# A change to a kernel

A Trainium2 kernel in raw Bass. Each change is traced through the code before it is run; then its result is given, and at the end why.

## The kernel

This version passes the check below. Parts that the changes do not touch are left out, as marked.

~~~python
from contextlib import ExitStack
import concourse.bass as bass
from concourse import mybir
ALU = mybir.AluOpType
ACT = mybir.ActivationFunctionType
F32 = mybir.dt.float32
I32 = mybir.dt.int32
AX_X = mybir.AxisListType.X
ds = bass.ds
P = 128
D = 64
T = 8
GE = P * T
W = 48
RING = 3
NP = 125
BLK = 5
CN = NP * BLK
BC = BLK * D
FAR = -20000.0
def steps(eng, count, unroll, body):
    assert count % unroll == 0
    for slot in range(unroll):
        body(slot, slot)
    with eng.Fori(1, count // unroll) as turn:
        for slot in range(unroll):
            body(turn * unroll + slot, slot)
def wait_step(eng, sem, g, each=1):
    if not isinstance(g, int) or g >= 0:
        eng.wait_ge(sem, (g + 1) * each)
def build(nc, x, src, dst, edge_attr, edge_weight, w1, b1, w2, b2, u1, c1, u2, c2, out):
    N = x.shape[0]
    E = src.shape[0]
    NB = N // NP
    CHUNKS = NB // BLK
    FULL = E // GE
    GROUPS = FULL + 1
    OVERLAP = FULL * GE - (E - GE)
    HALF_A = GROUPS - 97
    HALF = (HALF_A, GROUPS - HALF_A)
    PARAMETERS = 11
    WINDOWS = -(-N // W)
    assert N == NB * NP and NB == CHUNKS * BLK and CHUNKS % 2 == 0 and FULL % RING == 0
    table1 = nc.dram_tensor("table1", (N, D), F32, kind="Internal").ap()
    table2 = nc.dram_tensor("table2", (N, D), F32, kind="Internal").ap()
    with ExitStack() as ctx:
        def sb(name, shape, dt=F32):
            return ctx.enter_context(nc.sbuf_tensor(name, shape, dt))
        def psum(name, shape):
            return ctx.enter_context(nc.psum_tensor(name, shape, F32))
        def sem(name):
            return ctx.enter_context(nc.semaphore(name))
        x_all = sb("x_all", [NP, NB * D])
        cent = sb("cent", [NP, NB * D])
        row_sum = sb("row_sum", [NP, NB])
        mean = sb("mean", [NP, NB])
        var = sb("var", [NP, NB])
        std = sb("std", [NP, NB])
        rstd = sb("rstd", [NP, NB])
        h_stage = sb("h_stage", [NP, 2, BC])
        row_stage = sb("row_stage", [NP, 2, BC])
        node_cols = sb("node_cols", [P, N])
        hT = node_cols[0:D + 1, :]
        sq = node_cols[0:NP, 0:NB * D]
        acc1 = sb("acc1", [D + 1, N + W])
        late = sb("late", [P, N + W])
        acc2 = late[0:D, :]
        t_stage = sb("t_stage", [D, 2, CN])
        early = late[:, 0:6 * GE].rearrange("g (k h e) -> g k h e", k=3, h=2)
        wgt_g = early[:, 0]
        dst_i = early[:, 1].bitcast(I32)
        src_i = early[:, 2].bitcast(I32)
        key_g = sb("key_g", [P, GE])
        hi = sb("hi", [P, 2])
        lo = sb("lo", [P, 2])
        base = sb("base", [P, 2])
        bad = sb("bad", [P, 2])
        above = sb("above", [P, 2])
        bad_all = sb("bad_all", [P, 1])
        fast_f = sb("fast_f", [P, 1])
        fast_i = sb("fast_i", [P, 1], I32)
        base_row = sb("base_row", [1, GROUPS], I32)
        rel = sb("rel", [P, GROUPS, T])
        idx = sb("idx", [P, GROUPS + RING, T], I32)
        wgt = sb("wgt", [P, GROUPS, T])
        idx_ring = sb("idx_ring", [P, RING, T], I32)
        ea_ring = sb("ea_ring", [P, RING, T * D])
        eaT = sb("eaT", [P, RING, T // 2, P])
        rows = sb("rows", [P, RING, T, D])
        pre = sb("pre", [P, RING, T, D])
        hid = sb("hid", [P, RING, T, D + 1])
        hot = sb("hot", [P, RING, T, W])
        key_now = sb("key_now", [P, RING, T])
        ident = sb("ident", [P, P])
        ones = sb("ones", [P, P])
        iota = sb("iota", [P, W])
# ... lines 97 to 107 left out
        pair = [psum(f"pair{i}", [P, 2, 512]) for i in range(4)]
        def wide(slot):
            return pair[slot][0:D, :, :].rearrange("f b n -> f (b n)")[:, 0:BLK * P].rearrange(
                "f (b n) -> f b n", n=P)
# ... lines 112 to 116 left out
        wgt_loaded = sem("wgt_loaded")
        par_loaded = sem("par_loaded")
        consts_set = sem("consts_set")
        pool_step = sem("pool_step")
        pe_held = sem("pe_held")
        pool_held = sem("pool_held")
        ones_set = sem("ones_set")
        key_made = sem("key_made")
        key_turned = sem("key_turned")
        key_kept = sem("key_kept")
        range_made = sem("range_made")
        bad_made = sem("bad_made")
        bad_summed = sem("bad_summed")
        fast_made = sem("fast_made")
# ... lines 131 to 148 left out
        t1_made = sem("t1_made")
        t1_staged = sem("t1_staged")
        t1_stored = [sem(f"t1_stored{s}") for s in range(2)]
        acc2_set = sem("acc2_set")
        c2_added = sem("c2_added")
        idx_ready = sem("idx_ready")
        gathered = [sem(f"gathered{s}") for s in range(RING)]
# ... lines 156 to 164 left out
        acc_added = sem("acc_added")
        turn_made = sem("turn_made")
        group_done = sem("group_done")
        above_made = sem("above_made")
        bad_counted = sem("bad_counted")
# ... lines 170 to 178 left out
        x1_made = sem("x1_made")
        h2_staged = sem("h2_staged")
        t2_stored = [sem(f"t2_stored{s}") for s in range(2)]
        a_staged = sem("a_staged")
        a_turned = sem("a_turned")
        out_staged = sem("out_staged")
        out_stored = [sem(f"out_stored{s}") for s in range(2)]
        def blocks(dram, c):
            return dram[ds(c * CN, CN), :].rearrange("(b p) f -> p b f", p=NP)
        def chunked(t, c):
            return t[:, ds(c * BC, BC)]
        def by_block(ap):
            return ap.rearrange("p (b f) -> p b f", f=D)
        def spread(ap, n):
            return ap.rearrange("p (b o) -> p b o", o=1).to_broadcast([ap.shape[0], ap.shape[1], n])
        def group_rows(dram, h):
            g0, n = (0, HALF[0]) if h == 0 else (HALF[0], HALF[1] - 1)
            return dram[g0 * GE:(g0 + n) * GE].rearrange("(g e) -> g e", e=GE), n
        def edge_row(g):
            return E - GE if isinstance(g, int) and g == FULL else g * GE
        def gathered_wait(eng, g, slot, before):
            turns = -(-(before - slot) // RING) if before else 0
            if isinstance(g, int):
                eng.wait_ge(gathered[slot], (g // RING + 1 + turns) * 16 * T)
            else:
                eng.wait_ge(gathered[slot], ((g - slot) // RING + 1 + turns) * 16 * T)
        block = ctx.enter_context(nc.Block())
        @block.sync
        def _(sp):
            sp.dma_start(by_block(x_all[:, :]), x.rearrange("(b p) f -> p b f", p=NP)).then_inc(x_loaded, 16)
            def load_groups(tile, dram, loaded):
                for h in range(2):
                    source, n = group_rows(dram, h)
                    sp.dma_start(tile[0:n, h, :], source).then_inc(loaded, 16)
                n = HALF[1] - 1
                sp.dma_start(tile[n:n + 1, 1, :],
                             dram[E - GE:E].rearrange("(o e) -> o e", o=1)).then_inc(loaded, 16)
            load_groups(src_i, src, src_loaded)
            load_groups(dst_i, dst, dst_loaded)
            load_groups(wgt_g, edge_weight, wgt_loaded)
            def load_ea(g, slot):
                wait_step(sp, ea_turned, g - RING)
                rows_of = edge_attr[ds(edge_row(g), GE), :].rearrange("(p t) f -> p (t f)", t=T)
                sp.dma_start(ea_ring[:, slot, :], rows_of).then_inc(ea_loaded[slot], 16)
# ... lines 223 to 228 left out
            def store_t2(c, slot):
                wait_step(sp, h2_staged, c)
                sp.dma_start(blocks(table2, c), by_block(h_stage[:, slot, :])).then_inc(t2_stored[slot], 16)
            steps(sp, CHUNKS, 2, store_t2)
            def store_out(c, slot):
                wait_step(sp, out_staged, c)
                sp.dma_start(blocks(out, c), by_block(row_stage[:, slot, :])).then_inc(out_stored[slot], 16)
            steps(sp, CHUNKS, 2, store_out)
            for s in range(2):
                sp.wait_ge(t1_stored[s], 16 * CHUNKS // 2)
                sp.wait_ge(t2_stored[s], 16 * CHUNKS // 2)
                sp.wait_ge(out_stored[s], 16 * CHUNKS // 2)
        @block.gpsimd
        def _(pool):
# ... lines 243 to 252 left out
            for to, of in ((w1a[:, :], w1[0:D, :]), (w1b2[0:D, 0:D], w1[D:2 * D, :]),
# ... lines 254 to 257 left out
                           (b1_bc[:, :], b1.rearrange("(o f) -> o f", o=1).to_broadcast([NP, D])),
                           (c2_bc[:, :], c2.rearrange("(o f) -> o f", o=1).to_broadcast([NP, D]))):
                pool.dma_start(to, of).then_inc(par_loaded, 16)
            pool.memset(hid[:, :, :, D:D + 1], 1.0).then_inc(consts_set, 1)
            pool.memset(idx[:, GROUPS:, :], 0).then_inc(consts_set, 1)
            pool.memset(acc1[:, :], 0.0).then_inc(consts_set, 1)
            def gather(table, g, slot, used, before, refills):
                wait_step(pool, idx_ready, g + refills)
                wait_step(pool, used, g - RING + before)
                pool.sem_inc(pool_held, 1)
                for t in range(T):
                    pool.indirect_dma_start(
                        out=rows[:, slot, t, :], out_offset=None, in_=table,
                        in_offset=bass.IndirectOffsetOnAxis(ap=idx_ring[:, slot, t:t + 1], axis=0),
                    ).then_inc(gathered[slot], 16)
# ... lines 273 to 277 left out
            gather(table1, FULL, 0, pre_made, 0, 0)
            pool.wait_ge(pre_made, GROUPS)
            for s in range(2):
                pool.wait_ge(t2_stored[s], 16 * CHUNKS // 2)
            steps(pool, FULL, RING, lambda g, slot: gather(table2, g, slot, group_done, GROUPS, GROUPS + RING))
            gather(table2, FULL, 0, group_done, GROUPS, GROUPS + RING)
        @block.scalar
        def _(act):
            def layer_norm(n):
                act.wait_ge(ln_cent, n)
                act.activation(sq[:, :], cent[:, :], ACT.Square).then_inc(ln_sq, 1)
                act.wait_ge(ln_var, n)
                act.activation(std[:, :], var[:, :], ACT.Sqrt, bias=eps[0:NP, :], scale=1.0 / D).then_inc(ln_std, 1)
                act.wait_ge(ln_norm, n)
            def refill_idx(g, slot):
                act.copy(idx_ring[:, slot, :], idx[:, ds(g, 1), :].rearrange("p o t -> p (o t)")
                         if not isinstance(g, int) else idx[:, g, :]).then_inc(idx_ready, 1)
# ... lines 295 to 302 left out
                act.copy(t_stage[:, slot, :].rearrange("f (b n) -> f b n", n=NP),
                         wide(slot)[:, :, 0:NP]).then_inc(hT_staged, 1)
            steps(act, CHUNKS, 2, stage_h)
            act.wait_ge(consts_set, 8)
            act.wait_ge(key_kept, 4)
            for s in range(RING):
                refill_idx(s, s)
# ... lines 310 to 331 left out
            for s in range(RING):
                refill_idx(s, s)
            def pass2(g, slot):
                wait_step(act, group_done, g + GROUPS)
                refill_idx(g + RING, slot)
            steps(act, FULL, RING, pass2)
            act.wait_ge(turn_made, 2)
            def stage_a(c, slot):
                wait_step(act, a_turned, c - 2)
                act.copy(t_stage[:, slot, :], acc2[:, ds(c * CN, CN)]).then_inc(a_staged, 1)
            steps(act, CHUNKS, 2, stage_a)
        @block.tensor
        def _(pe):
# ... lines 345 to 349 left out
            pe.wait_ge(w2_kept, 1)
            pe.matmul(pair[3][0:D + 1, 1, 0:D], w2bT[:, :], u1b[:, :], start=True, stop=True).then_inc(w2u_made, 1)
            pe.wait_ge(w2u_kept, 1)
            def turn(k):
                h = k % 2
                n = HALF[h]
                if k < 4:
                    pe.wait_ge(key_made, k + 1)
                for q in range(2):
                    if 2 * k + q >= 2:
                        pe.wait_ge(key_kept, 2 * k + q - 1)
                    for t in range(4):
                        source = (key_g if k < 4 else wgt_g[:, h, :])[0:n, :].rearrange("g (p t) -> g t p", t=T)[:, 4 * q + t, :]
                        last = pe.transpose(pair[3][:, q, t * P:t * P + n], source, ident[0:n, 0:n])
                    last.then_inc(key_turned, 1)
            for k in range(2):
                turn(k)
            def chunk1(c, slot):
# ... lines 368 to 376 left out
                for b in range(BLK):
                    last = pe.matmul(tall(slot)[:, b * D:(b + 1) * D], t_stage[:, slot, b * NP:(b + 1) * NP],
                                     w1a[:, :], start=True, stop=True)
                last.then_inc(t1_made, 1)
            steps(pe, CHUNKS, 2, chunk1)
            pe.wait_ge(key_kept, 4)
            pe.wait_ge(bad_made, 2)
            pe.matmul(pair[3][:, 0, 0:2], ones[:, :], bad[:, :], start=True, stop=True).then_inc(bad_summed, 1)
            for h in range(2):
                pe.wait_ge(range_made, 3 * 2 + 1 + h)
                pe.transpose(pair[3][0:1, 1, h * P:h * P + HALF[h]], base[0:HALF[h], h:h + 1],
                             ident[0:HALF[h], 0:HALF[h]]).then_inc(base_turned, 1)
            pe.wait_ge(base_made, 1)
            for k in range(2, 4):
                turn(k)
            pe.wait_ge(wgt_loaded, 48)
            for k in range(4, 6):
                turn(k)
            pe.wait_ge(key_kept, 12)
            pe.wait_ge(consts_set, 8)
            pe.wait_ge(fast_made, 2)
            fast = pe.value_load(fast_i[0:1, 0:1], min_val=0, max_val=1)
            def products(g, slot):
                pe.wait_ge(ea_loaded[slot], g // RING * 16 + 16) if isinstance(g, int) else \
                    pe.wait_ge(ea_loaded[slot], (g - slot) // RING * 16 + 16)
                wait_step(pe, eaT_kept, g - RING)
                for a in range(T // 2):
                    last = pe.transpose(pair[slot][:, 0, a * P:(a + 1) * P],
                                        ea_ring[:, slot, a * P:(a + 1) * P], ident[:, :])
                last.then_inc(ea_turned, 1)
                wait_step(pe, eaT_kept, g)
                wait_step(pe, pre_made, g - RING)
                for a in range(T // 2):
                    last = pe.matmul(pair[slot][:, 1, a * P:(a + 1) * P], eaT[:, slot, a, :], w1b2[:, :],
                                     start=True, stop=True)
                last.then_inc(q_made, 1)
            def segment(lhs, slot, bank, m):
                for t in range(T):
                    last = pe.matmul(pair[3][0:m, bank, 0:W], lhs[:, slot, t, 0:m], hot[:, slot, t, :],
                                     start=(t == 0), stop=(t == T - 1))
                return last
            def fast1(g, slot):
                products(g, slot)
                wait_step(pe, hot_made, g)
                wait_step(pe, hid_made, g)
                wait_step(pe, acc_added, g - 1)
                segment(hid, slot, 0, D + 1).then_inc(group_done, 1)
            def fast2(g, slot):
                wait_step(pe, hot_weighed, g)
                gathered_wait(pe, g, slot, GROUPS)
                wait_step(pe, acc_added, g + GROUPS - 1)
                segment(rows, slot, 0, D).then_inc(group_done, 1)
            def slow1(g, slot):
                products(g, slot)
                wait_step(pe, hid_made, g)
                windows(lambda: segment(hid, slot, 0, D + 1), whot_made, g, g)
            def slow2(g, slot):
                gathered_wait(pe, g, slot, GROUPS)
                windows(lambda: segment(rows, slot, 0, D), whot_weighed, g, g + GROUPS)
# ... lines 436 to 450 left out
            def chunk2(c, slot):
# ... lines 452 to 462 left out
                for b in range(BLK):
                    last = pe.matmul(tall(slot)[:, b * D:(b + 1) * D], t_stage[:, slot, b * NP:(b + 1) * NP],
                                     u2_s[:, :], start=True, stop=True)
                last.then_inc(up_made, 1)
            steps(pe, CHUNKS, 2, chunk2)
            with pe.If(fast > 0):
                steps(pe, FULL, RING, fast2)
                fast2(FULL, 0)
            with pe.Else():
                steps(pe, FULL, RING, slow2)
                slow2(FULL, 0)
# ... lines 474 to 483 left out
        def _(dve):
            def layer_norm(n):
                xv, cv = by_block(x_all[:, :]), by_block(cent[:, :])
                dve.tensor_reduce(row_sum[:, :], xv, AX_X, ALU.add).then_inc(ln_sum, 1)
                dve.wait_ge(ln_sum, n)
                dve.tensor_scalar(mean[:, :], row_sum[:, :], 1.0 / D, None, ALU.mult).then_inc(ln_mean, 1)
                dve.wait_ge(ln_mean, n)
                dve.tensor_tensor(cv, xv, spread(mean[:, :], D), ALU.subtract).then_inc(ln_cent, 1)
                dve.wait_ge(ln_sq, n)
                dve.tensor_reduce(var[:, :], by_block(sq[:, :]), AX_X, ALU.add).then_inc(ln_var, 1)
                dve.wait_ge(ln_std, n)
                dve.reciprocal(rstd[:, :], std[:, :]).then_inc(ln_rstd, 1)
                dve.wait_ge(ln_rstd, n)
                dve.tensor_tensor(cv, cv, spread(rstd[:, :], D), ALU.mult).then_inc(ln_norm, 1)
            dve.wait_ge(consts_set, 8)
            dve.wait_ge(x_loaded, 16)
            layer_norm(1)
            dve.wait_ge(w2_turned, 1)
            dve.tensor_copy(w2bT[:, :], pair[3][0:D, 0, 0:D + 1]).then_inc(w2_kept, 1)
            dve.wait_ge(w2u_made, 1)
            dve.tensor_copy(w2u[:, :], pair[3][0:D + 1, 1, 0:D]).then_inc(w2u_kept, 1)
            def keep(k, to):
                h = k % 2
                g0, n = h * HALF[0], HALF[h]
                for q in range(2):
                    dve.wait_ge(key_turned, 2 * k + q + 1)
                    dve.tensor_copy(to[:, g0:g0 + n, 4 * q:4 * q + 4].rearrange("p g t -> p t g"),
                                    pair[3][:, q, :].rearrange("p (t g) -> p t g", g=P)[:, :, 0:n]).then_inc(key_kept, 1)
# ... lines 512 to 540 left out
            for h in range(2):
                n = HALF[h]
                dve.scalar_tensor_tensor(out=bad[0:n, h:h + 1], in0=lo[0:n, h:h + 1], scalar=base[0:n, h:h + 1],
                                         in1=above[0:n, h:h + 1], op0=ALU.is_lt, op1=ALU.add).then_inc(bad_made, 1)
            dve.wait_ge(bad_summed, 1)
            dve.tensor_reduce(bad_all[:, :], pair[3][:, 0, 0:2], AX_X, ALU.add).then_inc(bad_counted, 1)
            dve.wait_ge(bad_counted, 1)
            dve.tensor_scalar(fast_f[:, :], bad_all[:, :], 0.5, None, ALU.is_lt).then_inc(fast_made, 1)
            dve.wait_ge(fast_made, 1)
            dve.tensor_copy(fast_i[:, :], fast_f[:, :]).then_inc(fast_made, 1)
            for h in range(2):
                dve.tensor_tensor(base[0:HALF[h], h:h + 1], base[0:HALF[h], h:h + 1], fast_f[0:HALF[h], :],
# ... lines 553 to 558 left out
            for k in range(2, 4):
                n = HALF[k - 2]
                dve.wait_ge(key_turned, 2 * k)
                made = dve.tensor_scalar(key_g[0:n, :], dst_i[0:n, k - 2, :], base[0:n, k - 2:k - 1], None, ALU.subtract)
                if k == 3:
                    made.then_inc(last_made, 1)
                    dve.wait_ge(last_made, 1)
                    dve.memset(key_g[n - 1:n, 0:OVERLAP], FAR).then_inc(key_made, 1)
                else:
                    made.then_inc(key_made, 1)
                keep(k, rel)
            dve.wait_ge(wgt_loaded, 48)
            for k in range(4, 6):
                keep(k, wgt)
            dve.memset(acc2, 0.0).then_inc(acc2_set, 1)
            dve.tensor_tensor(by_block(x_all[:, :]), by_block(x_all[:, :]),
                              c2_bc[:, :].rearrange("p (o f) -> p o f", o=1).to_broadcast([NP, NB, D]),
                              ALU.add).then_inc(c2_added, 1)
            dve.wait_ge(base_made, 1)
            dve.wait_ge(fast_made, 2)
            dve.wait_ge(consts_set, 8)
            dve.wait_ge(acc2_set, 1)
            fast = dve.value_load(fast_i[0:1, 0:1], min_val=0, max_val=1)
            iota_bc = iota[:, :].rearrange("p (o w) -> p o w", o=1).to_broadcast([P, T, W])
            def over_window(ap):
                return ap.rearrange("p (t o) -> p t o", o=1).to_broadcast([P, T, W])
            def at_group(table, g):
                return table[:, g, :] if isinstance(g, int) else table[:, ds(g, 1), :].rearrange("p o t -> p (o t)")
# ... lines 587 to 592 left out
            def accumulate(acc, m, start, n, done):
                to = acc[:, ds(start, W)]
                dve.tensor_tensor(to, to, pair[3][0:m, 0, 0:W], ALU.add).then_inc(done, 1)
            def fast1(g, slot):
# ... lines 597 to 600 left out
                add_product(g, slot)
                wait_step(dve, group_done, g)
                wait_step(dve, acc_added, g - 1)
                accumulate(acc1, D + 1, start, g, acc_added)
            def fast2(g, slot):
                wait_step(dve, group_done, g - RING + GROUPS)
                dve.tensor_tensor(hot[:, slot, :, :], iota_bc, over_window(at_group(rel, g)),
                                  ALU.is_equal).then_inc(hot_made, 1)
                start = dve.value_load(base_row[0:1, ds(g, 1)], min_val=0, max_val=N)
                wait_step(dve, hot_made, g + GROUPS)
                dve.tensor_tensor(hot[:, slot, :, :], hot[:, slot, :, :], over_window(at_group(wgt, g)),
                                  ALU.mult).then_inc(hot_weighed, 1)
                wait_step(dve, group_done, g + GROUPS)
                wait_step(dve, acc_added, g + GROUPS - 1)
                accumulate(acc2, D, start, g, acc_added)
            def windows(acc, m, g, slot, done, weigh):
                n0 = (g + done) * WINDOWS
                dve.tensor_copy(key_now[:, slot, :], at_group(rel, g)).then_inc(key_moved, 1)
# ... lines 619 to 636 left out
            def slow2(g, slot):
                windows(acc2, D, g, slot, GROUPS, True)
                dve.wait_ge(group_done, g + 1 + GROUPS)
# ... lines 640 to 651 left out
            steps(dve, CHUNKS, 2, chunk2)
            dve.wait_ge(x1_made, CHUNKS)
            layer_norm(2)
            with dve.If(fast > 0):
                steps(dve, FULL, RING, fast2)
                fast2(FULL, 0)
                dve.wait_ge(acc_added, 2 * GROUPS)
            with dve.Else():
                steps(dve, FULL, RING, slow2)
                slow2(FULL, 0)
# ... lines 662 to 669 left out
_INS = ['x', 'src', 'dst', 'edge_attr_64', 'edge_weight', 'L0_gnn_W1', 'L0_gnn_b1', 'L0_gnn_W2', 'L0_gnn_b2',
        'L0_gnn_U1', 'L0_gnn_c1', 'L0_gnn_U2', 'L0_gnn_c2']
def kernel(**inputs):
# ... lines 673 to 678 left out
    for name in _INS:
        a = _np.ascontiguousarray(inputs[name])
        arrays[f"in_{name}_dram"] = a
        args.append(nc.dram_tensor(f"in_{name}_dram", a.shape, _mybir.dt.from_np(a.dtype), kind="ExternalInput").ap())
    shape = _np.asarray(inputs['x']).shape
    args.append(nc.dram_tensor("out_0_dram", shape, _mybir.dt.float32, kind="ExternalOutput").ap())
# ... lines 685 to 688 left out
~~~

## The check

Each version is built for the chip and then run in the instruction-level simulator with its race detector on. The run must end, and the outputs must be finite and agree with the reference within bounds. A version can fail by a data race, a semaphore race, a deadlock, NaN or inf, wrong values, a read of memory that it has not written, or a refusal by the build. The simulator fills memory that was never written with NaN and refuses most reads of bytes that still belong to an earlier tile.

## Change 1, to the kernel above

~~~diff
--- before.py
+++ after.py
@@ -5,7 +5,10 @@
 ACT = mybir.ActivationFunctionType
 F32 = mybir.dt.float32
 I32 = mybir.dt.int32
+BF16 = mybir.dt.bfloat16
+F16 = mybir.dt.float16
 AX_X = mybir.AxisListType.X
+AX_XY = mybir.AxisListType.XY
 ds = bass.ds
 P = 128
 D = 64
@@ -17,6 +20,10 @@
 BLK = 5
 CN = NP * BLK
 BC = BLK * D
+WT = 7
+BATCH = RING * T
+DRING = 4
+PARTS = 3
 FAR = -20000.0
 def steps(eng, count, unroll, body):
     assert count % unroll == 0
@@ -36,10 +43,13 @@
     FULL = E // GE
     GROUPS = FULL + 1
     OVERLAP = FULL * GE - (E - GE)
-    HALF_A = GROUPS - 97
-    HALF = (HALF_A, GROUPS - HALF_A)
+    BATCHES = 32
+    HALF = (GROUPS - RING * BATCHES, RING * BATCHES)
+    NHI = -(-N // P)
+    NLAST = N - (NHI - 1) * P
     PARAMETERS = 11
     WINDOWS = -(-N // W)
+    assert HALF[0] % RING == 1
     assert N == NB * NP and NB == CHUNKS * BLK and CHUNKS % 2 == 0 and FULL % RING == 0
     table1 = nc.dram_tensor("table1", (N, D), F32, kind="Internal").ap()
     table2 = nc.dram_tensor("table2", (N, D), F32, kind="Internal").ap()
@@ -51,7 +61,10 @@
         def sem(name):
             return ctx.enter_context(nc.semaphore(name))
         x_all = sb("x_all", [NP, NB * D])
-        cent = sb("cent", [NP, NB * D])
+        mid = sb("mid", [P, NB * D])
+        cent = mid[0:NP, :]
+        h2 = mid[:, 0:(NHI - 1) * D].rearrange("p (h f) -> p h f", f=D)
+        h2_last = sb("h2_last", [P, D])
         row_sum = sb("row_sum", [NP, NB])
         mean = sb("mean", [NP, NB])
         var = sb("var", [NP, NB])
@@ -59,10 +72,11 @@
         rstd = sb("rstd", [NP, NB])
         h_stage = sb("h_stage", [NP, 2, BC])
         row_stage = sb("row_stage", [NP, 2, BC])
-        node_cols = sb("node_cols", [P, N])
+        nodes = sb("nodes", [P, 2 * N + W])
+        node_cols = nodes[:, 0:N]
         hT = node_cols[0:D + 1, :]
         sq = node_cols[0:NP, 0:NB * D]
-        acc1 = sb("acc1", [D + 1, N + W])
+        acc1 = nodes[0:D + 1, N:]
         late = sb("late", [P, N + W])
         acc2 = late[0:D, :]
         t_stage = sb("t_stage", [D, 2, CN])
@@ -74,7 +88,7 @@
         hi = sb("hi", [P, 2])
         lo = sb("lo", [P, 2])
         base = sb("base", [P, 2])
-        bad = sb("bad", [P, 2])
+        bad = sb("bad", [P, 3])
         above = sb("above", [P, 2])
         bad_all = sb("bad_all", [P, 1])
         fast_f = sb("fast_f", [P, 1])
@@ -84,11 +98,30 @@
         idx = sb("idx", [P, GROUPS + RING, T], I32)
         wgt = sb("wgt", [P, GROUPS, T])
         idx_ring = sb("idx_ring", [P, RING, T], I32)
-        ea_ring = sb("ea_ring", [P, RING, T * D])
-        eaT = sb("eaT", [P, RING, T // 2, P])
+        rings = sb("rings", [P, NHI * BATCH * WT])
+        ea_ring = rings[:, 0:RING * T * D].rearrange("p (s f) -> p s f", s=RING)
+        eaT = rings[:, RING * T * D:2 * RING * T * D].rearrange("p (s a e) -> p s a e", s=RING, e=P)
+        pre = rings[:, 2 * RING * T * D:3 * RING * T * D].rearrange("p (s t f) -> p s t f", s=RING, f=D)
+        hid_end = 3 * RING * T * D + RING * T * (D + 1)
+        hid = rings[:, 3 * RING * T * D:hid_end].rearrange("p (s t f) -> p s t f", s=RING, f=D + 1)
         rows = sb("rows", [P, RING, T, D])
-        pre = sb("pre", [P, RING, T, D])
-        hid = sb("hid", [P, RING, T, D + 1])
+        adjacency = [nodes[:, 0:NHI * BATCH * WT].rearrange("p (h c) -> p h c", h=NHI),
+                     rings[:, :].rearrange("p (h c) -> p h c", h=NHI)]
+        d_key = rings[0:HALF[1], hid_end:hid_end + GE]
+        d_hi = rings[0:HALF[1], hid_end + GE:hid_end + 2 * GE].bitcast(I32)
+        assert hid_end + 2 * GE <= NHI * BATCH * WT
+        t_base = sb("t_base", [HALF[1], T])
+        t_hi = sb("t_hi", [HALF[1], 1])
+        t_lo = sb("t_lo", [HALF[1], 1])
+        t_above = sb("t_above", [HALF[1], 1])
+        tile_row = sb("tile_row", [1, HALF[1], T], I32)
+        tile_key = sb("tile_key", [P, T, HALF[1]])
+        tile_lo = sb("tile_lo", [P, T, HALF[1]])
+        tile_w = sb("tile_w", [P, PARTS, T, HALF[1]])
+        tile_wb = sb("tile_wb", [P, T, HALF[1]], BF16)
+        hot_key = sb("hot_key", [P, DRING, NHI * WT], BF16)
+        hot_lo = sb("hot_lo", [P, DRING, PARTS, P], BF16)
+        iota_key = sb("iota_key", [P, NHI * WT], F16)
         hot = sb("hot", [P, RING, T, W])
         key_now = sb("key_now", [P, RING, T])
         ident = sb("ident", [P, P])
@@ -117,6 +150,19 @@
         wgt_loaded = sem("wgt_loaded")
         par_loaded = sem("par_loaded")
         consts_set = sem("consts_set")
+        t_base_made = sem("t_base_made")
+        t_rel_made = sem("t_rel_made")
+        t_range_made = sem("t_range_made")
+        t_above_made = sem("t_above_made")
+        t_hi_made = sem("t_hi_made")
+        t_lo_made = sem("t_lo_made")
+        w_split = sem("w_split")
+        h2_loaded = sem("h2_loaded")
+        tile_hot = sem("tile_hot")
+        tile_made = sem("tile_made")
+        tile_kept = sem("tile_kept")
+        tile_added = sem("tile_added")
+        applied = sem("applied")
         pool_step = sem("pool_step")
         pe_held = sem("pe_held")
         pool_held = sem("pool_held")
@@ -149,7 +195,6 @@
         t1_made = sem("t1_made")
         t1_staged = sem("t1_staged")
         t1_stored = [sem(f"t1_stored{s}") for s in range(2)]
-        acc2_set = sem("acc2_set")
         c2_added = sem("c2_added")
         idx_ready = sem("idx_ready")
         gathered = [sem(f"gathered{s}") for s in range(RING)]
@@ -183,6 +228,8 @@
         a_turned = sem("a_turned")
         out_staged = sem("out_staged")
         out_stored = [sem(f"out_stored{s}") for s in range(2)]
+        def build_bank(i):
+            return pair[i // 2][:, i % 2, 0:NHI * WT]
         def blocks(dram, c):
             return dram[ds(c * CN, CN), :].rearrange("(b p) f -> p b f", p=NP)
         def chunked(t, c):
@@ -191,28 +238,30 @@
             return ap.rearrange("p (b f) -> p b f", f=D)
         def spread(ap, n):
             return ap.rearrange("p (b o) -> p b o", o=1).to_broadcast([ap.shape[0], ap.shape[1], n])
-        def group_rows(dram, h):
-            g0, n = (0, HALF[0]) if h == 0 else (HALF[0], HALF[1] - 1)
-            return dram[g0 * GE:(g0 + n) * GE].rearrange("(g e) -> g e", e=GE), n
-        def edge_row(g):
-            return E - GE if isinstance(g, int) and g == FULL else g * GE
+        def edge_row(place):
+            return E - GE if isinstance(place, int) and place == 0 else (place - 1) * GE
         def gathered_wait(eng, g, slot, before):
             turns = -(-(before - slot) // RING) if before else 0
             if isinstance(g, int):
                 eng.wait_ge(gathered[slot], (g // RING + 1 + turns) * 16 * T)
             else:
                 eng.wait_ge(gathered[slot], ((g - slot) // RING + 1 + turns) * 16 * T)
+        def rest_of_half(eng, body):
+            with eng.Fori(BATCHES, (HALF[0] - 1) // RING) as turn:
+                for slot in range(RING):
+                    body(turn * RING + slot, slot)
+            body(HALF[0] - 1, 0)
         block = ctx.enter_context(nc.Block())
         @block.sync
         def _(sp):
             sp.dma_start(by_block(x_all[:, :]), x.rearrange("(b p) f -> p b f", p=NP)).then_inc(x_loaded, 16)
             def load_groups(tile, dram, loaded):
-                for h in range(2):
-                    source, n = group_rows(dram, h)
-                    sp.dma_start(tile[0:n, h, :], source).then_inc(loaded, 16)
-                n = HALF[1] - 1
-                sp.dma_start(tile[n:n + 1, 1, :],
-                             dram[E - GE:E].rearrange("(o e) -> o e", o=1)).then_inc(loaded, 16)
+                sp.dma_start(tile[0:1, 0, :], dram[E - GE:E].rearrange("(o e) -> o e", o=1)).then_inc(loaded, 16)
+                split = (HALF[0] - 1) * GE
+                sp.dma_start(tile[1:HALF[0], 0, :],
+                             dram[0:split].rearrange("(g e) -> g e", e=GE)).then_inc(loaded, 16)
+                sp.dma_start(tile[0:HALF[1], 1, :],
+                             dram[split:FULL * GE].rearrange("(g e) -> g e", e=GE)).then_inc(loaded, 16)
             load_groups(src_i, src, src_loaded)
             load_groups(dst_i, dst, dst_loaded)
             load_groups(wgt_g, edge_weight, wgt_loaded)
@@ -230,6 +279,10 @@
                 wait_step(sp, h2_staged, c)
                 sp.dma_start(blocks(table2, c), by_block(h_stage[:, slot, :])).then_inc(t2_stored[slot], 16)
             steps(sp, CHUNKS, 2, store_t2)
+            for s in range(2):
+                sp.wait_ge(t2_stored[s], 16 * CHUNKS // 2)
+            sp.dma_start(h2, table2[0:(NHI - 1) * P, :].rearrange("(h p) f -> p h f", p=P)).then_inc(h2_loaded, 16)
+            sp.dma_start(h2_last[0:NLAST, :], table2[(NHI - 1) * P:N, :]).then_inc(h2_loaded, 16)
             def store_out(c, slot):
                 wait_step(sp, out_staged, c)
                 sp.dma_start(blocks(out, c), by_block(row_stage[:, slot, :])).then_inc(out_stored[slot], 16)
@@ -258,6 +311,9 @@
                            (b1_bc[:, :], b1.rearrange("(o f) -> o f", o=1).to_broadcast([NP, D])),
                            (c2_bc[:, :], c2.rearrange("(o f) -> o f", o=1).to_broadcast([NP, D]))):
                 pool.dma_start(to, of).then_inc(par_loaded, 16)
+            pool.iota(iota_key[:, :], [[1, NHI * WT]], base=0, channel_multiplier=0,
+                      allow_small_or_imprecise_dtypes=True).then_inc(consts_set, 1)
+            pool.memset(h2_last[:, :], 0.0).then_inc(consts_set, 1)
             pool.memset(hid[:, :, :, D:D + 1], 1.0).then_inc(consts_set, 1)
             pool.memset(idx[:, GROUPS:, :], 0).then_inc(consts_set, 1)
             pool.memset(acc1[:, :], 0.0).then_inc(consts_set, 1)
@@ -279,8 +335,16 @@
             pool.wait_ge(pre_made, GROUPS)
             for s in range(2):
                 pool.wait_ge(t2_stored[s], 16 * CHUNKS // 2)
-            steps(pool, FULL, RING, lambda g, slot: gather(table2, g, slot, group_done, GROUPS, GROUPS + RING))
-            gather(table2, FULL, 0, group_done, GROUPS, GROUPS + RING)
+            def gather2(g, slot):
+                gather(table2, g, slot, group_done, GROUPS, GROUPS + RING)
+            pool.wait_ge(fast_made, 2)
+            fast = pool.value_load(fast_i[0:1, 0:1], min_val=0, max_val=1)
+            with pool.If(fast > 0):
+                steps(pool, HALF[0] - 1, RING, gather2)
+                gather2(HALF[0] - 1, 0)
+            with pool.Else():
+                steps(pool, FULL, RING, gather2)
+                gather2(FULL, 0)
         @block.scalar
         def _(act):
             def layer_norm(n):
@@ -303,7 +367,7 @@
                 act.copy(t_stage[:, slot, :].rearrange("f (b n) -> f b n", n=NP),
                          wide(slot)[:, :, 0:NP]).then_inc(hT_staged, 1)
             steps(act, CHUNKS, 2, stage_h)
-            act.wait_ge(consts_set, 8)
+            act.wait_ge(consts_set, 10)
             act.wait_ge(key_kept, 4)
             for s in range(RING):
                 refill_idx(s, s)
@@ -334,7 +398,27 @@
             def pass2(g, slot):
                 wait_step(act, group_done, g + GROUPS)
                 refill_idx(g + RING, slot)
-            steps(act, FULL, RING, pass2)
+            def dense_turn(j, b):
+                if not isinstance(j, int):
+                    act.wait_ge(applied, j - 1)
+                for u in range(RING):
+                    for t in range(T):
+                        i = j * BATCH + u * T + t
+                        act.wait_ge(tile_made, i + 1)
+                        c = (u * T + t) * WT
+                        act.copy(adjacency[b][:, :, c:c + WT],
+                                 build_bank(t % DRING).rearrange("p (h w) -> p h w", w=WT)).then_inc(tile_kept, 1)
+                        if t == 3 and (u or not isinstance(j, int) or j):
+                            pass2(j * RING + u - 1, (u - 1) % RING)
+            act.wait_ge(fast_made, 2)
+            fast = act.value_load(fast_i[0:1, 0:1], min_val=0, max_val=1)
+            with act.If(fast > 0):
+                steps(act, BATCHES, 2, dense_turn)
+                pass2(RING * BATCHES - 1, RING - 1)
+                rest_of_half(act, pass2)
+            with act.Else():
+                steps(act, FULL, RING, pass2)
+                pass2(FULL, 0)
             act.wait_ge(turn_made, 2)
             def stage_a(c, slot):
                 wait_step(act, a_turned, c - 2)
@@ -351,16 +435,22 @@
             pe.matmul(pair[3][0:D + 1, 1, 0:D], w2bT[:, :], u1b[:, :], start=True, stop=True).then_inc(w2u_made, 1)
             pe.wait_ge(w2u_kept, 1)
             def turn(k):
-                h = k % 2
+                h = k % 2 if k < 6 else 1
                 n = HALF[h]
-                if k < 4:
-                    pe.wait_ge(key_made, k + 1)
+                if k not in (4, 5, 8, 9):
+                    pe.wait_ge(key_made, k + 1 if k < 4 else k - 1)
                 for q in range(2):
                     if 2 * k + q >= 2:
                         pe.wait_ge(key_kept, 2 * k + q - 1)
-                    for t in range(4):
-                        source = (key_g if k < 4 else wgt_g[:, h, :])[0:n, :].rearrange("g (p t) -> g t p", t=T)[:, 4 * q + t, :]
-                        last = pe.transpose(pair[3][:, q, t * P:t * P + n], source, ident[0:n, 0:n])
+                    for t in range(4 * q, 4 * q + 4):
+                        if k < 6:
+                            of = key_g[0:n, :] if k < 4 else wgt_g[0:n, h, :]
+                            of = of.rearrange("g (p t) -> g t p", t=T)[:, t, :]
+                        elif k < 9:
+                            of = (d_key, key_g[0:n, :], wgt_g[0:n, 1, :])[k - 6][:, t * P:(t + 1) * P]
+                        else:
+                            of = t_base[:, t:t + 1]
+                        last = pe.transpose(pair[3][0:of.shape[1], q, (t % 4) * P:(t % 4) * P + n], of, ident[0:n, 0:n])
                     last.then_inc(key_turned, 1)
             for k in range(2):
                 turn(k)
@@ -380,8 +470,8 @@
                 last.then_inc(t1_made, 1)
             steps(pe, CHUNKS, 2, chunk1)
             pe.wait_ge(key_kept, 4)
-            pe.wait_ge(bad_made, 2)
-            pe.matmul(pair[3][:, 0, 0:2], ones[:, :], bad[:, :], start=True, stop=True).then_inc(bad_summed, 1)
+            pe.wait_ge(bad_made, 3)
+            pe.matmul(pair[3][:, 0, 0:3], ones[:, :], bad[:, :], start=True, stop=True).then_inc(bad_summed, 1)
             for h in range(2):
                 pe.wait_ge(range_made, 3 * 2 + 1 + h)
                 pe.transpose(pair[3][0:1, 1, h * P:h * P + HALF[h]], base[0:HALF[h], h:h + 1],
@@ -392,8 +482,10 @@
             pe.wait_ge(wgt_loaded, 48)
             for k in range(4, 6):
                 turn(k)
-            pe.wait_ge(key_kept, 12)
-            pe.wait_ge(consts_set, 8)
+            for k in range(6, 10):
+                turn(k)
+            pe.wait_ge(key_kept, 20)
+            pe.wait_ge(consts_set, 10)
             pe.wait_ge(fast_made, 2)
             fast = pe.value_load(fast_i[0:1, 0:1], min_val=0, max_val=1)
             def products(g, slot):
@@ -421,11 +513,40 @@
                 wait_step(pe, hid_made, g)
                 wait_step(pe, acc_added, g - 1)
                 segment(hid, slot, 0, D + 1).then_inc(group_done, 1)
-            def fast2(g, slot):
+            def segment2(g, slot, bank):
                 wait_step(pe, hot_weighed, g)
                 gathered_wait(pe, g, slot, GROUPS)
-                wait_step(pe, acc_added, g + GROUPS - 1)
-                segment(rows, slot, 0, D).then_inc(group_done, 1)
+                segment(rows, slot, bank, D).then_inc(group_done, 1)
+            def apply(b, low, high):
+                for hi in range(low, high):
+                    of = h2_last[:, :] if hi == NHI - 1 else h2[:, hi, :]
+                    last = pe.matmul(pair[2][0:D, b % 2, 0:BATCH * WT], of, adjacency[b % 2][:, hi, :],
+                                     start=(hi == 0), stop=(hi == NHI - 1))
+                return last
+            def dense_turn(j, b):
+                first = isinstance(j, int) and j == 0
+                for u in range(RING):
+                    for t in range(T):
+                        i = j * BATCH + u * T + t
+                        pe.wait_ge(tile_hot, i + 1)
+                        wait_step(pe, tile_kept, i - DRING)
+                        for k in range(PARTS):
+                            last = pe.matmul(build_bank(t % DRING), hot_lo[:, t % DRING, k, :],
+                                             hot_key[:, t % DRING, :], start=(k == 0), stop=(k == PARTS - 1))
+                        last.then_inc(tile_made, 1)
+                        if not first:
+                            if u == 0 and t == 0:
+                                pe.wait_ge(tile_kept, j * BATCH)
+                                if isinstance(j, int):
+                                    pe.wait_ge(h2_loaded, 32)
+                                else:
+                                    pe.wait_ge(tile_added, (j - 2) * BATCH + 1)
+                            low = 2 * (u * T + t)
+                            last = apply(1 - b, low, NHI if low == 2 * BATCH - 2 else low + 2)
+                            if low == 2 * BATCH - 2:
+                                last.then_inc(applied, 1)
+                    wait_step(pe, acc_added, j * RING + u - 2 + GROUPS)
+                    segment2(j * RING + u, u, (b * RING + u) % 2)
             def slow1(g, slot):
                 products(g, slot)
                 wait_step(pe, hid_made, g)
@@ -465,9 +586,16 @@
                                      u2_s[:, :], start=True, stop=True)
                 last.then_inc(up_made, 1)
             steps(pe, CHUNKS, 2, chunk2)
+            pe.wait_ge(x1_made, CHUNKS)
             with pe.If(fast > 0):
-                steps(pe, FULL, RING, fast2)
-                fast2(FULL, 0)
+                steps(pe, BATCHES, 2, dense_turn)
+                pe.wait_ge(tile_kept, BATCHES * BATCH)
+                pe.wait_ge(tile_added, (BATCHES - 2) * BATCH + 1)
+                apply(BATCHES - 1, 0, NHI).then_inc(applied, 1)
+                def rest(g, slot):
+                    pe.wait_ge(acc_added, g + GROUPS)
+                    segment2(g, slot, 0)
+                rest_of_half(pe, rest)
             with pe.Else():
                 steps(pe, FULL, RING, slow2)
                 slow2(FULL, 0)
@@ -495,7 +623,7 @@
                 dve.reciprocal(rstd[:, :], std[:, :]).then_inc(ln_rstd, 1)
                 dve.wait_ge(ln_rstd, n)
                 dve.tensor_tensor(cv, cv, spread(rstd[:, :], D), ALU.mult).then_inc(ln_norm, 1)
-            dve.wait_ge(consts_set, 8)
+            dve.wait_ge(consts_set, 10)
             dve.wait_ge(x_loaded, 16)
             layer_norm(1)
             dve.wait_ge(w2_turned, 1)
@@ -542,8 +670,24 @@
                 n = HALF[h]
                 dve.scalar_tensor_tensor(out=bad[0:n, h:h + 1], in0=lo[0:n, h:h + 1], scalar=base[0:n, h:h + 1],
                                          in1=above[0:n, h:h + 1], op0=ALU.is_lt, op1=ALU.add).then_inc(bad_made, 1)
+            n = HALF[1]
+            def tiles(ap):
+                return ap.rearrange("g (t e) -> g t e", t=T)
+            dve.tensor_copy(t_base[:, :], tiles(dst_i[0:n, 1, :])[:, :, 0]).then_inc(t_base_made, 1)
+            dve.wait_ge(t_base_made, 1)
+            dve.tensor_tensor(tiles(d_key), tiles(dst_i[0:n, 1, :]),
+                              t_base[:, :].rearrange("g (t o) -> g t o", o=1).to_broadcast([n, T, P]),
+                              ALU.subtract).then_inc(t_rel_made, 1)
+            dve.wait_ge(t_rel_made, 1)
+            dve.tensor_reduce(t_hi[:, :], d_key, AX_X, ALU.max).then_inc(t_range_made, 1)
+            dve.tensor_reduce(t_lo[:, :], d_key, AX_X, ALU.min).then_inc(t_range_made, 1)
+            dve.wait_ge(t_range_made, 2)
+            dve.tensor_scalar(t_above[:, :], t_hi[:, :], WT - 0.5, None, ALU.is_gt).then_inc(t_above_made, 1)
+            dve.wait_ge(t_above_made, 1)
+            dve.scalar_tensor_tensor(out=bad[0:n, 2:3], in0=t_lo[:, :], scalar=0.0, in1=t_above[:, :],
+                                     op0=ALU.is_lt, op1=ALU.add).then_inc(bad_made, 1)
             dve.wait_ge(bad_summed, 1)
-            dve.tensor_reduce(bad_all[:, :], pair[3][:, 0, 0:2], AX_X, ALU.add).then_inc(bad_counted, 1)
+            dve.tensor_reduce(bad_all[:, :], pair[3][:, 0, 0:3], AX_X, ALU.add).then_inc(bad_counted, 1)
             dve.wait_ge(bad_counted, 1)
             dve.tensor_scalar(fast_f[:, :], bad_all[:, :], 0.5, None, ALU.is_lt).then_inc(fast_made, 1)
             dve.wait_ge(fast_made, 1)
@@ -560,24 +704,54 @@
                 n = HALF[k - 2]
                 dve.wait_ge(key_turned, 2 * k)
                 made = dve.tensor_scalar(key_g[0:n, :], dst_i[0:n, k - 2, :], base[0:n, k - 2:k - 1], None, ALU.subtract)
-                if k == 3:
+                if k == 2:
                     made.then_inc(last_made, 1)
                     dve.wait_ge(last_made, 1)
-                    dve.memset(key_g[n - 1:n, 0:OVERLAP], FAR).then_inc(key_made, 1)
+                    dve.memset(key_g[0:1, 0:OVERLAP], FAR).then_inc(key_made, 1)
                 else:
                     made.then_inc(key_made, 1)
                 keep(k, rel)
             dve.wait_ge(wgt_loaded, 48)
             for k in range(4, 6):
                 keep(k, wgt)
-            dve.memset(acc2, 0.0).then_inc(acc2_set, 1)
+            n = HALF[1]
+            dve.tensor_scalar(d_hi, src_i[0:n, 1, :], 7, None, ALU.arith_shift_right).then_inc(t_hi_made, 1)
+            dve.wait_ge(t_hi_made, 1)
+            dve.scalar_tensor_tensor(out=d_key, in0=d_hi, scalar=float(WT), in1=d_key, op0=ALU.mult,
+                                     op1=ALU.add).then_inc(key_made, 1)
+            dve.wait_ge(key_made, 5)
+            dve.tensor_scalar(d_hi, src_i[0:n, 1, :], P - 1, None, ALU.bitwise_and).then_inc(t_lo_made, 1)
+            dve.wait_ge(t_lo_made, 1)
+            dve.wait_ge(key_turned, 8)
+            dve.tensor_copy(key_g[0:n, :], d_hi).then_inc(key_made, 1)
+            def keep_tiles(k, to):
+                for q in range(2):
+                    dve.wait_ge(key_turned, 2 * k + q + 1)
+                    dve.tensor_copy(to[:, 4 * q:4 * q + 4, :],
+                                    pair[3][0:to.shape[0], q, :].rearrange("p (t g) -> p t g", g=P)[:, :, 0:n]
+                                    ).then_inc(key_kept, 1)
+            keep_tiles(6, tile_key[:, :, :])
+            keep_tiles(7, tile_lo[:, :, :])
+            keep_tiles(8, tile_w[:, 0, :, :])
+            keep_tiles(9, tile_row[:, :, :].rearrange("o g t -> o t g"))
+            dve.wait_ge(key_kept, 18)
+            for k in range(PARTS - 1):
+                if k:
+                    dve.wait_ge(w_split, 3 * k)
+                dve.tensor_copy(tile_wb[:, :, :], tile_w[:, k, :, :]).then_inc(w_split, 1)
+                dve.wait_ge(w_split, 3 * k + 1)
+                dve.tensor_tensor(tile_w[:, k + 1, :, :], tile_w[:, k, :, :], tile_wb[:, :, :],
+                                  ALU.subtract).then_inc(w_split, 1)
+                dve.wait_ge(w_split, 3 * k + 2)
+                dve.tensor_copy(tile_w[:, k, :, :], tile_wb[:, :, :]).then_inc(w_split, 1)
+            dve.memset(acc2, 0.0).then_inc(tile_added, 1)
             dve.tensor_tensor(by_block(x_all[:, :]), by_block(x_all[:, :]),
                               c2_bc[:, :].rearrange("p (o f) -> p o f", o=1).to_broadcast([NP, NB, D]),
                               ALU.add).then_inc(c2_added, 1)
             dve.wait_ge(base_made, 1)
             dve.wait_ge(fast_made, 2)
-            dve.wait_ge(consts_set, 8)
-            dve.wait_ge(acc2_set, 1)
+            dve.wait_ge(consts_set, 10)
+            dve.wait_ge(tile_added, 1)
             fast = dve.value_load(fast_i[0:1, 0:1], min_val=0, max_val=1)
             iota_bc = iota[:, :].rearrange("p (o w) -> p o w", o=1).to_broadcast([P, T, W])
             def over_window(ap):
@@ -602,17 +776,64 @@
                 wait_step(dve, group_done, g)
                 wait_step(dve, acc_added, g - 1)
                 accumulate(acc1, D + 1, start, g, acc_added)
-            def fast2(g, slot):
+            def group_hot(g, slot):
                 wait_step(dve, group_done, g - RING + GROUPS)
                 dve.tensor_tensor(hot[:, slot, :, :], iota_bc, over_window(at_group(rel, g)),
                                   ALU.is_equal).then_inc(hot_made, 1)
-                start = dve.value_load(base_row[0:1, ds(g, 1)], min_val=0, max_val=N)
                 wait_step(dve, hot_made, g + GROUPS)
                 dve.tensor_tensor(hot[:, slot, :, :], hot[:, slot, :, :], over_window(at_group(wgt, g)),
                                   ALU.mult).then_inc(hot_weighed, 1)
+            def add_group(g, bank):
+                start = dve.value_load(base_row[0:1, ds(g, 1)], min_val=0, max_val=N)
                 wait_step(dve, group_done, g + GROUPS)
-                wait_step(dve, acc_added, g + GROUPS - 1)
-                accumulate(acc2, D, start, g, acc_added)
+                wait_step(dve, acc_added, g - 1 + GROUPS)
+                to = acc2[:, ds(start, W)]
+                dve.tensor_tensor(to, to, pair[3][0:D, bank, 0:W], ALU.add).then_inc(acc_added, 1)
+            def tile_bases(place):
+                return nc.values_load_multi_w_load_instructions(
+                    tile_row[0:1, ds(place, 1), :].rearrange("o g t -> o (g t)"),
+                    engines=[mybir.EngineType.DVE], min_val=0, max_val=N)[1]
+            def add_tile(start, i, bank):
+                to = acc2[:, ds(start, WT)]
+                dve.tensor_tensor(to, to, pair[2][0:D, bank, i * WT:(i + 1) * WT], ALU.add).then_inc(tile_added, 1)
+            def dense_turn(j, b):
+                first = isinstance(j, int)
+                for u in range(RING):
+                    g = j * RING + u
+                    group_hot(g, u)
+                    if not first:
+                        starts = tile_bases(g - 2 * RING)
+                        if u == 0:
+                            dve.wait_ge(applied, j - 1)
+                    for t in range(T):
+                        i = j * BATCH + u * T + t
+                        s = t % DRING
+                        wait_step(dve, tile_made, i - DRING)
+                        dve.tensor_scalar(hot_key[:, s, :], iota_key[:, :], tile_key[:, t, ds(g, 1)], None, ALU.is_equal)
+                        for k in range(PARTS):
+                            last = dve.tensor_scalar(hot_lo[:, s, k, :], iota_key[:, 0:P], tile_lo[:, t, ds(g, 1)],
+                                                     tile_w[:, k, t, ds(g, 1)], ALU.is_equal, ALU.mult)
+                        last.then_inc(tile_hot, 1)
+                        if not first:
+                            if t in (0, 4):
+                                dve.wait_ge(acc_added, g - 1 + GROUPS + (t == 4))
+                            dve.wait_ge(tile_added, (j - 2) * BATCH + u * T + t + 1)
+                            add_tile(starts[t], u * T + t, b)
+                        if t == 3 and not (first and j + u == 0):
+                            if not first:
+                                dve.wait_ge(tile_added, (j - 2) * BATCH + u * T + 4 + 1)
+                            add_group(g - 1, (b + u + 1) % 2)
+            def add_batch(b):
+                dve.wait_ge(applied, b + 1)
+                for u in range(RING):
+                    starts = tile_bases(b * RING + u)
+                    for t in range(T):
+                        dve.wait_ge(tile_added, b * BATCH + u * T + t + 1)
+                        add_tile(starts[t], u * T + t, b % 2)
+                dve.wait_ge(tile_added, (b + 1) * BATCH + 1)
+            def rest(g, slot):
+                group_hot(g, slot)
+                add_group(g, 0)
             def windows(acc, m, g, slot, done, weigh):
                 n0 = (g + done) * WINDOWS
                 dve.tensor_copy(key_now[:, slot, :], at_group(rel, g)).then_inc(key_moved, 1)
@@ -653,9 +874,14 @@
             dve.wait_ge(x1_made, CHUNKS)
             layer_norm(2)
             with dve.If(fast > 0):
-                steps(dve, FULL, RING, fast2)
-                fast2(FULL, 0)
-                dve.wait_ge(acc_added, 2 * GROUPS)
+                steps(dve, BATCHES, 2, dense_turn)
+                dve.wait_ge(tile_added, (BATCHES - 2) * BATCH + 1)
+                add_group(RING * BATCHES - 1, 1)
+                dve.wait_ge(acc_added, RING * BATCHES + GROUPS)
+                add_batch(BATCHES - 2)
+                rest_of_half(dve, rest)
+                dve.wait_ge(acc_added, HALF[0] + GROUPS)
+                add_batch(BATCHES - 1)
             with dve.Else():
                 steps(dve, FULL, RING, slow2)
                 slow2(FULL, 0)
~~~

### Trace

1. Hunks in order.
- Constants: WT=7, BATCH=24, DRING=4, PARTS=3. HALF becomes (GROUPS-96, 96), and NHI and NLAST are new.
- SBUF: `mid` holds cent and h2. `nodes` holds node_cols, acc1 and adjacency[0]. `rings` holds ea_ring, eaT, pre, hid, d_key, d_hi and adjacency[1]. `bad` grows to three columns. tile_*, hot_key, hot_lo and iota_key are new.
- Semaphores: t_*, w_split, h2_loaded, tile_hot, tile_made, tile_kept, tile_added and applied are added; acc2_set is removed.
- SP: the tail group becomes place 0, and h2 is loaded from table2.
- Pool: two more constants, and gather2 under an If.
- ACT: dense_turn copies PSUM tiles into adjacency. PE: turns 6..9, tile builds, apply and segment2. DVE: tile preparation and weight split, then dense_turn, add_tile, add_group, add_batch and rest.

2. Sizes. `early` needs N+W >= 6144, and N is a multiple of 1250, so N >= 6250. The exact N and E are not printed. N=6250 gives NHI=49, NLAST=106 and NHI*WT=343 <= 512, so one fp32 build fits a bank. hid_end=4608+1560=6168, plus 2048 is 8216 <= 49*168=8232. adjacency[0] uses 8232 of 2N+W=12548. h2 uses 48*64=3072 of 3200. With GROUPS=196, HALF=(100,96) and 100%3=1. The SBUF total is near 210 KB of about 208 KiB, but the parameter tiles and the input sizes are not shown, so it cannot be formed exactly. This stays a residual risk.

3. Is the place renumbering consistent? Place 0 loads E-GE. Half 0 rows 1..99 load groups 0..98, and half 1 rows 0..95 load 99*GE to 195*GE, which is 96 rows. `edge_row` gives (place-1)*GE, so place 195 reads group 194. The masking moves to `key_g[0:1, 0:OVERLAP]` at k=2, partition 0, after last_made. The dense half contains no masked edges. The three pieces match.

4. Turns 6..9. key_made reaches 4 after k=3, then 5 for d_key and 6 for key_g. PE waits k-1, that is 5 and 6. key_g is overwritten only after key_turned 8, and d_hi only after key_made 5 and t_hi_made. Bank reuse at k=6 q=0 waits key_kept 11, the bank-0 copy of k=5. keep_tiles ends at 20, which PE awaits. For k=9 the output is pair[3][0:1,...] from t_base of 96 partitions, read into tile_row's one partition. acc2 overlays src, dst and wgt, and its memset follows key_turned 20, so PE has finished reading them.

5. Weight split. w_split runs 1,2,3 for k=0 and 4,5,6 for k=1. The final copy into part 1 has no wait of its own, but the acc2 memset is issued behind it and `dve.wait_ge(tile_added, 1)` waits for that; the Trainium skill gives VectorE a strict FIFO. Parts 0 and 1 are exactly bf16, and rounding part 2 leaves a tiny residue. Keys reach 48*7+6=342, exact in F16. Both pointer scalars are fp32, so they share a dtype as the skill requires.

6. Fast test. Column 2 of `bad` flags any tile with a key below 0 or above 6, and the matmul now sums three columns after bad_made 3. Rows 96..127 of column 2 need a memset, which lies in omitted pool lines and is not guessed at. If the test fails, the window path runs, and its pass2(FULL) reads idx row 198 of 199, zeroed by the pool memset.

7. Aliases. Could a build tile overwrite live hT, acc1 or rings? PE waits `x1_made, CHUNKS` before its first tile, and ACT has passed layer_norm(2), including ln_norm after DVE's read of sq, in its own order. h2 lands over cent only after both t2_stored counts, and each store follows its staging. The rows of h2_last from 106 on stay zero, and NaN cannot enter apply from there. chunk3's body is omitted.

8. First trips. j=0, u=0, t=0: DVE writes slot 0, tile_hot 1. PE builds bank 0 of pair[0], tile_made 1, and ACT copies it, tile_kept 1. Tile 4 reuses bank 0 only after tile_kept 1, and DVE reuses slot 0 only after tile_made 1. No collision follows. PE ends u=0 with group 0 into pair[3] bank 0. DVE adds it at u=1, t=3, and ACT refills its index at u=1, t=3. Do these wait on each other? Group 1 needs only acc_added GROUPS, and its tiles do not need group 0's add beyond DVE's t=3, which group_done already satisfies. The loop advances.

9. j=1: PE waits tile_kept 24 and h2_loaded 32, then applies batch 0 to pair[2] bank 0, two slices per tile. At low=46 it takes 46..48, and applied becomes 1. These accumulations have bank zero regions separate from the builds and segments, so `start` clears nobody else's bits.

10. Middle trip j=2: ACT waits applied 1 before reusing adjacency[0]. PE waits tile_kept 48 and tile_added 1, then applies batch 1 into bank 1. DVE waits applied 1 and adds batch 0 from bank 0 with places g-6=0..2. At j=3 PE rewrites bank 0 after tile_added 25, exactly the memset plus 24 additions. Every producer of these waits lies in an earlier turn, so no cycle appears among them.

11. acc2 overlap. Tile adds wait for the preceding tile_added. At t=0 acc_added is g-1+GROUPS, and at t=4 it is g+GROUPS after add_group(g-1). add_group follows the wait for t=3's tile add. Segment parity matches: PE uses (b*3+u)%2 and DVE (b+u+1)%2 for g-1. PE's bank reuse waits for group g-2 to be added.

12. Last trips. After j=31 batches 0..29 are added, tile_added 721. Group 95 is read from bank 1. add_batch(30) needs applied 31, supplied by PE turn 31. PE applies batch 31 after tile_kept 768 and tile_added 721 into bank 1. rest covers 96..98 in the single Fori trip, then 99. PE waits acc_added g+GROUPS for bank 0. add_batch(31) awaits applied 32 and ends at 769. Pool gathers the same 100 places; ACT pass2 refills through index 102, in range. A wait in omitted final code for acc_added 2*GROUPS would be a hang, but none is printed.

13. Other builder points: ds-indexed pointer scalars and eight loaded bases per group. The Trainium skill does not say how many registers are free. consts_set rises by exactly two, and the printed waits become 10.

14. Weighing: no printed count, bank or alias fails. The riskiest access is the adjacency overlay with pair[2] double buffering, closed by `act.wait_ge(applied, j - 1)` and `pe.wait_ge(tile_added, (j - 2) * BATCH + 1)`. The remaining risk is SBUF space or a build limit. The forecast is a pass.

Verdict before the run: it passes the check (chance of passing: 77 in 100).

### Result

The version passed the check.

## Why change 1 passed

A near version deadlocked:

~~~text
DeadlockException: Deadlock detected!
simulate(): machine quiescent with 24 timeline(s) still parked — deadlock:
  core 0 I-1819: parked on SemWait { wait: SyncWait { sync_type: semaphore, id: 123, ant_name: Some("key_made"), wait_mode: sem_ge_imm, wait_value: Some(7), wait_reg: None }, receive_overhead_ns: 12 }
  core 0 I-336: parked on SemWait { wait: SyncWait { sync_type: semaphore, id: 154, ant_name: Some("idx_ready"), wait_mode: sem_ge_reg, wait_value: None, wait_reg: Some("Pool_tmp_332") }, receive_overhead_ns: 8 }
[cut]
~~~

From that version to this one (the hunks that bear on the fault; 8 others are left out):

~~~diff
--- before.py
+++ after.py
@@ -439,6 +438,6 @@
                 h = k % 2 if k < 6 else 1
                 n = HALF[h]
-                if k not in (4, 5, 8):
-                    pe.wait_ge(key_made, k + 1 if k < 4 else k - 1 if k < 8 else k - 2)
+                if k not in (4, 5, 8, 9):
+                    pe.wait_ge(key_made, k + 1 if k < 4 else k - 1)
                 for q in range(2):
                     if 2 * k + q >= 2:
~~~

The easiest place to break was the added `turn(6)` to `turn(9)` on PE. `key_made` receives four increments from the group keys, a fifth from `d_key` and a sixth from the low bits in `key_g`; nothing printed raises it further. This version guards the wait with `if k not in (4, 5, 8, 9)`, so k=6 waits for 5 and k=7 for 6.

The near version excluded only 4, 5 and 8 and used `k - 2` above k=7, so k=9 waited for 7. The message shows exactly that: `key_made`, `wait_value: Some(7)`. With PE parked there, group work stops, and Pool's parked `idx_ready` wait is likely a consequence; the message does not name the chain.

Dropping the wait is safe. `t_base` is written before `dve.wait_ge(t_base_made, 1)`, and DVE reaches the fifth `key_made` increment only after that wait. PE has already waited for 5, so its k=9 read is ordered. Rule, from the code: a semaphore wait is met only if enough increments exist.

The other differing hunks are not printed, and the near run says nothing of them. In this version the `acc2` memset is the first increment of `tile_added`, so its waits carry one extra: 1 at j=2, 25 at j=3, 721 after the loop, 769 at the end.

On a chip. No chip run of this version is shown, and a pass in the simulator leaves that open.

The trace in hindsight. The forecast was right. Step 4 decided it, counting `key_made` to 6 against PE waits of 5 and 6; it left unsaid what orders `t_base` at k=9.

Step 5 is loose once and false once. "has no wait of its own" holds only for the completion of that copy: `w_split` 5 is awaited before it, and its sixth increment is never awaited. "rounding part 2 leaves a tiny residue" is false: 24 significant bits less two 8-bit roundings leave at most 8, so part 2 is exact barring underflow.

Step 2's "near 210 KB" was a guess, and its N and GROUPS=196 were assumed; the build settles space. Step 6 (`bad` column 2), step 7 (layer_norm(2) on ACT, chunk3) and step 12's final wait rested on left-out lines. The run settles them and step 13's registers for these inputs.

To carry over. When a helper with a semaphore threshold computed from its index is extended to more indices, count the increments that exist for each new threshold, and where an index is exempted, find the earlier wait that orders its operand.
